# A change to a kernel

A Trainium2 kernel in raw Bass. Each change is traced through the code before it is run; then its result is given, and at the end why.

## The inputs

From the reference program:

~~~python
kernel_name = 'mk_decoder_postln_d1_seqx_r4_3a9f37'
~~~

The reference program's inputs, by name, type and shape:

~~~text
x: float32 [4, 512, 512]
ctx_2048: float32 [4, 512, 512]
L0_attn_Wq: float32 [512, 512]
L0_attn_Wkv_down: float32 [512, 128]
L0_attn_Wk_up: float32 [128, 512]
L0_attn_Wv_up: float32 [128, 512]
L0_xattn_W_qkv: float32 [1536, 512]
L0_xattn_W_o: float32 [512, 512]
L0_xattn_beta_q: float32 []
L0_xattn_beta_k: float32 []
L0_xattn_gate: float32 []
L0_xattn_log_tau: float32 []
L0_ffn_Wg: float32 [8, 512, 512]
L0_ffn_Wu: float32 [8, 512, 512]
L0_ffn_Wd: float32 [8, 512, 512]
L0_ffn_Ga: float32 [2, 512, 64]
L0_ffn_Gb: float32 [2, 64, 512]
L0_ffn_Ua: float32 [2, 512, 64]
L0_ffn_Ub: float32 [2, 64, 512]
L0_ffn_Da: float32 [2, 512, 64]
L0_ffn_Db: float32 [2, 64, 512]
L0_ffn_Wr: float32 [512, 8]
L0_ffn_temperature: float32 [1]
~~~

## The kernel

This version passes the check below. Parts that the changes do not touch are left out, as marked.

~~~python
import math
from contextlib import ExitStack
import numpy as np
import concourse.bass as bass
from concourse import mybir
from concourse.alu_op_type import AluOpType as ALU
ACT = mybir.ActivationFunctionType
AX = mybir.AxisListType.X
F32 = mybir.dt.float32
F16 = mybir.dt.float16
BF16 = mybir.dt.bfloat16
P = 128
B, S, D = 4, 512, 512
H, HD, NOPE = 16, 32, 8
ROPE = HD - NOPE
LAT = 128
E, F, R = 8, 512, 64
NL = 2
TOPK = 54
TT = S // P
DT = D // P
# ... lines 22 to 26 left out
SX = 16.0
SW = 64.0
SQ = 4.0
SV = 16.0
SP = 1024.0
SM = 16.0
SNM = 64.0
# ... lines 34 to 76 stand in the diff
    row.5 turn.4 fold.3 row.6 turn.5 fold.4 row.7 fold.5
# ... lines 78 to 90 stand in the diff
    return [u for u in seq if u[0] not in kinds]
A_FIN = [("res", t) for t in range(TT)] + [("ln", 0)]
# ... lines 93 to 121 left out
B_BANK = {"aT": (3, 0, 2, 3),
# ... lines 123 to 131 left out
B_NEXT = ("wo", "cT", "A", "CW", "xT", "sc")
def bank_before(bank, seq, n, earlier):
    at = lambda u: bank[u[0]][u[1]] if u[0] in bank else None
# ... lines 135 to 158 left out
PART = {1: "A", 5: "E", 6: "A", 2: "D", 7: "A", 3: "E", 4: "C"}
W_BLK = {1: 0, 2: 1, 4: 2, 5: 3, 6: 4, 7: 5, 3: 6}
X_BLK = {1: 0, 2: 1, 3: 3, 5: 4, 7: 5, 6: 6, 4: 7}
M_BLK = {1: 0, 2: 1, 4: 2, 5: 3, 6: 4, 7: 5, 3: 6}
# ... lines 163 to 171 left out
class Chain:
    def __init__(self, eng, sem, base=0):
        self.eng, self.sem, self.base, self.n = eng, sem, base, 0
    def link(self, ins, wait=None):
        self.n += 1
        ins.then_inc(self.sem, 1)
        (wait or self.eng.wait_ge)(self.sem, self.base + self.n)
    def step(self, ins):
        self.n += 1
        ins.then_inc(self.sem, 1)
    def passed(self, wait=None):
        (wait or self.eng.wait_ge)(self.sem, self.base + self.n)
def decoder(nc, a):
    ctx = ExitStack()
    def sem(name):
        return ctx.enter_context(nc.semaphore(name))
    def sb(stack, name, shape, dt=F32):
        return stack.enter_context(nc.sbuf_tensor(name, shape, dt))
    with ctx:
        banks = ctx.enter_context(nc.psum_tensor("banks", [P, 8, 512], F32))
# ... lines 192 to 208 left out
        sa = ctx.enter_context(ExitStack())
        x_in = sb(sa, "x_in", [P, TT, D])
        xT = sb(sa, "xT", [P, 2, DT, S], F16)
        cT = sb(sa, "cT", [P, 2, S], F16)
        wq = sb(sa, "wq", [P, 2, DT, D], F16)
        wkvd = sb(sa, "wkvd", [P, 2, DT, LAT], F16)
        wku = sb(sa, "wku", [P, 2, D], F16)
        wvu = sb(sa, "wvu", [P, 2, D], F16)
        rows = sb(sa, "rows", [P, 4, H, HD])
        turn_a = sb(sa, "turn_a", [P, H, ROPE // 2, 2])
# ... lines 219 to 233 stand in the diff
        rsum = sb(sa, "rsum", [P, G, TT])
# ... lines 235 to 246 stand in the diff
        la_raw = qflat[:, 0:3072].bitcast(F32).rearrange("p (n t r) -> p n t r", n=6, t=4)
        laT = qflat[0:R, 3072:5120].rearrange("p (a h n) -> p a h n", a=2, h=2)
        lb_raw = kflat[:, 0:6144].bitcast(F32).rearrange("p (n d) -> p n d", n=6)
        lb16 = kflat[:, 6144:8192].rearrange("p (a h n) -> p a h n", a=2, h=2)
        sa.close()
# ... lines 252 to 288 left out
        w_fold = nc.dram_tensor("w_fold", (2, 3, D, F), F32, kind="Internal").ap()
        w_loaded = [sem(f"w_loaded{n}") for n in range(4)]
        cossin_loaded = sem("cossin_loaded")
        consts = sem("consts")
# ... lines 293 to 295 left out
        x_loaded = sem("x_loaded")
        res_loaded = sem("res_loaded")
# ... lines 298 to 303 stand in the diff
        cat_hi = sem("cat_hi")
        cat_lo = sem("cat_lo")
# ... lines 306 to 308 left out
        st_ready = sem("st_ready")
        exp_done = sem("exp_done")
        p_hi = sem("p_hi")
        p_lo_pool = sem("p_lo_pool")
        p_lo_dve = sem("p_lo_dve")
        norm_step = sem("norm_step")
        res_read = sem("res_read")
        comb_step = sem("comb_step")
# ... lines 317 to 339 left out
        b_ln = sem("b_ln")
        b_rstd = sem("b_rstd")
# ... lines 342 to 349 stand in the diff
        lora_lo = sem("lora_lo")
        lora_mm = sem("lora_mm")
# ... lines 352 to 381 left out
        def a_bank(u):
            return banks[:, A_BANK[u[0]][u[1]], :]
        def a_count(b, u):
# ... lines 385 to 390 stand in the diff
            return b * 4 + (u[1] + 1)
        def upto(b, u):
# ... lines 393 to 449 left out
        K3 = 3 * HD
        LORA = [("Ga", "Gb"), ("Ua", "Ub"), ("Da", "Db")]
        WN = ["Wg", "Wu", "Wd"]
        block = ctx.enter_context(nc.Block())
        @block.sync
        def _(sp):
            def load_x(dst, b, done):
                sp.dma_start(dst[:, :, :], a["x"][b].rearrange("(t p) d -> p t d", p=P)).then_inc(done, 16)
            load_x(x_in, 0, x_loaded)
# ... lines 459 to 470 stand in the diff
            sp.dma_start(wr_raw[:, :, :], a["Wr"].rearrange("(t p) e -> p t e", p=P)).then_inc(s_loaded, 16)
            for n, name in enumerate(("gate", "beta_q", "beta_k", "log_tau")):
# ... lines 473 to 481 stand in the diff
                sp.wait_ge(lora_added, 4 * (n + 1))
                sp.dma_start(w_fold[n // 3, n % 3].rearrange("(t p) n -> p t n", p=P), w_raw[n])\
# ... lines 484 to 486 left out
            sp.wait_ge(a_drained["v"], a_upto(0, ("v", TT - 1)))
# ... lines 488 to 502 left out
            sp.wait_ge(a_drained["v"], a_upto(B - 1, ("v", TT - 1)))
            move_values(B - 1, 0)
            move_values(B - 1, 1)
            def load_x1(b):
# ... lines 507 to 513 stand in the diff
            load_context(0)
            sp.dma_start(raw_o[:, :, :], a["W_o"].rearrange("(t p) n -> p t n", p=P)).then_inc(bo_loaded, 16)
            sp.wait_ge(res_read, (B - 1) * TT + FREE)
            load_x(x_res, B - 1, res_loaded)
            sp.wait_ge(st_ready, B * H + FREE)
# ... lines 519 to 526 left out
            def load_slice(q):
                e, m, f = SLICES[q]
                src = w_fold[e, m] if e < NL else a[WN[m]][e]
                if m < 2:
                    src = src.rearrange("(t p) (h i n) -> i p t h n", p=P, h=2, i=2)[f]
                    dst = stage[:, q % 2].rearrange("p (t h n) -> p t h n", t=4, h=2)
                else:
                    src = src.rearrange("(h i p) n -> i p h n", h=2, i=2)[f]
# ... lines 535 to 553 left out
        def _(pool):
            for s in [max_done, st_ready, exp_done, p_lo_pool, p_lo_dve, roped, cat_lo, nm_ready, v_moved[0], v_moved[1], comb_done, res_read,
                      att_ready, x2_kept] + \
                    [d[k] for d in (a_ready, a_drained) for k in A_PER] + [d[k] for d in (b_ready, b_drained) for k in B_BANK] + \
                    [b_low[k] for k in COPIED]:
                pool.sem_inc(s, FREE)
            for t in (identf, ident16, identb):
                pool.memset(t[:, :], 0.0).then_inc(consts, 1)
            pool.memset(mask_qk[:, :], 0.0).then_inc(consts, 1)
            pool.memset(mask_kq[:, :], 0.0).then_inc(consts, 1)
# ... lines 564 to 571 stand in the diff
            pool.affine_select(out=mask_qk[:, :], in_=mask_qk[:, :], compare_op=ALU.is_ge, fill=NEG, base=0,
                               pattern=[[-1, P]], channel_multiplier=1).then_inc(consts, 1)
# ... lines 574 to 580 stand in the diff
                               pattern=[[0, H // G], [-1, G], [0, S]], channel_multiplier=1).then_inc(own_rows, 1)
            pool.wait_ge(own_rows, 2)
            pool.wait_ge(cossin_loaded, 16)
            def heads(seq, b, nxt):
                for k, i in seq:
                    if k == "rope":
# ... lines 587 to 590 left out
                        for j, dst in ((0, turn_a), (1, turn_b)):
                            cs = cossin[:, j, t].unsqueeze(1).to_broadcast([P, H, ROPE // 2, 2])
                            nc.gpsimd.tensor_tensor(dst[:, :, :, :], pair, cs, ALU.mult).then_inc(roped, 1)
                        pool.wait_ge(roped, n * 4 + (2 + FREE))
                        half = NOPE + ROPE // 2
                        nc.gpsimd.tensor_tensor(rows[:, i % 4, :, NOPE:half], turn_a[:, :, :, 0], turn_a[:, :, :, 1],
                                                ALU.subtract).then_inc(roped, 1)
# ... lines 598 to 606 stand in the diff
            heads(own_part(A_POOL, A_NEXT), B - 1, None)
            def cross(seq, nxt):
                for k, t in seq:
                    dst = {"cT": cxT, "A": kq, "CW": cw}[k]
                    pool.wait_ge(b_hi[k], count(nxt, (k, t)))
                    nc.gpsimd.tensor_tensor(dst[:, 1, t, :], copyf[:, COPIED[k][t], :], dst[:, 0, t, :], ALU.subtract)\
# ... lines 613 to 696 left out
        def _(pe):
            def three(out, l, r, n, done=None):
                for i in range(n):
                    for j, (x, y) in enumerate(((0, 0), (0, 1), (1, 0))):
                        mm = nc.tensor.matmul(out, l(x, i), r(y, i), start=(i == 0 and j == 0),
                                              stop=(i == n - 1 and j == 2))
# ... lines 703 to 709 stand in the diff
                        continue
                    u = (k, i)
                    own = nxt if k in A_NEXT else b
                    if k in A_BANK:
                        bank, done = a_bank(u), a_ready[A_KIND.get(k, k)]
                        v, before = bank_before(A_BANK, seq, n, earlier)
                        if v is not None:
                            of = nxt if v[0] in A_NEXT else b
                            pe.wait_ge(a_drained[A_KIND.get(v[0], v[0])], a_upto(of - 1 if before else of, v))
                    if k == "xT":
                        if i == 0:
                            pe.wait_ge(x_loaded, own * 16 + 16)
                        for t in range(TT):
                            mm = nc.tensor.transpose(bank[:, t * P:(t + 1) * P], x_in[:, t, i * P:(i + 1) * P], identf[:, :])
# ... lines 724 to 728 left out
                    elif k == "row":
# ... lines 730 to 735 left out
                        else:
                            if i == 1:
                                pe.wait_ge(w_lo, 4)
                                pe.wait_ge(a_drained["c"], a_upto(own, ("c", 0)))
                            three(bank, lambda x, j: cT[:, x, ts], lambda y, j: wku[:, y, :], 1, done)
                    elif k == "v":
# ... lines 742 to 760 stand in the diff
                            nc.tensor.matmul(max_ps[:, o:o + w], qcT[0:K3, i, t * P:(t + 1) * P], kcT[0:K3, i, 0:w],
                                             start=True, stop=False)
                            mm = nc.tensor.matmul(max_ps[:, o + w - P:o + w], identb[:, :], mask_qk[:, :],
                                                  start=False, stop=True)
                        mm.then_inc(max_ready, 1)
                    elif k in ("mT", "mTn"):
                        pe.wait_ge(nm_ready, own * (H // G) + (i + 1 + FREE))
                        out = bank.bitcast(F16)
                        for t in range(TT):
                            mm = nc.tensor.transpose(out[:, t * P:(t + 1) * P], nm16[:, t, :], ident16[:, :])
                        mm.then_inc(done, 1)
                    elif k == "bk":
                        if i == 0:
                            pe.wait_ge(own_rows, 2)
                        if i % G == 0:
                            pe.wait_ge(a_drained["mT"], a_upto(own, ("mT", i // G)))
                        pe.wait_ge(exp_done, own * H + (i + FREE))
                        for t in range(TT):
                            w = S - t * P
                            o = OFF[TT - t]
                            nc.tensor.matmul(st_ps[:, o:o + w], kcT[0:K3 + G, i, t * P:(t + 1) * P],
                                             qcT[0:K3 + G, i, t * P:S], start=True, stop=False)
# ... lines 783 to 802 stand in the diff
                    mm = nc.tensor.transpose(banks[0:R, 4 + n % 2, t * P:(t + 1) * P], la_raw[:, n, t, :], identf[:, :])
                mm.then_inc(la_turned, 1)
            def low_rank(n):
                pe.wait_ge(lora_lo, 2 * (n + 1))
                for t in range(4):
                    ts = slice(t * P, (t + 1) * P)
# ... lines 809 to 811 left out
            for u in A_START_PE:
                if u[0] == "turn":
                    turn_factor(u[1])
                elif u[0] == "fold":
                    low_rank(u[1])
# ... lines 817 to 826 stand in the diff
                heads(A_PE, b, b + 1, A_PE)
# ... lines 828 to 834 stand in the diff
                    u = (k, t)
                    own = nxt if k in B_NEXT else b
                    if k in B_BANK:
                        v, before = bank_before(B_BANK, seq, n, earlier)
                        if v is not None:
                            of = nxt if v[0] in B_NEXT else b
                            pe.wait_ge(b_drained[v[0]], upto(of - 1 if before else of, v))
                        bank = b_bank(u)
                    if k == "cT":
                        if t == 0:
                            pe.wait_ge(ctx_loaded, own * 16 + 16)
                        for i in range(4):
                            mm = nc.tensor.transpose(bank[:, i * P:(i + 1) * P], c_raw[:, i, t * P:(t + 1) * P], identf[:, :])
                        mm.then_inc(b_ready[k], 1)
                    elif k == "wo":
                        if t == 0:
                            pe.wait_ge(bo_loaded, 16)
                        for i in range(4):
                            mm = nc.tensor.transpose(bank[:, i * P:(i + 1) * P], raw_o[:, i, t * P:(t + 1) * P], identf[:, :])
# ... lines 854 to 913 left out
            for r, (kind, n, f) in enumerate(C_ROUNDS):
                e, p = n // 2, n % 2
                for m, x in STEPS:
# ... lines 917 to 928 left out
                    if kind == "in":
# ... lines 930 to 933 left out
                        mm = product(banks[:, bank, :], lambda h, i: w16[x][:, f, h, W_BLK[m], i], lambda h, i: xc[:, p, h, X_BLK[m], i],
                                     2, first, True)
                    else:
# ... lines 937 to 940 left out
                        for t in range(2):
                            ts = slice((2 * x + t) * P, (2 * x + t + 1) * P)
                            mm = product(banks[:, bank, t * 256:(t + 1) * 256], lambda h, i: mid16[:, (2 * n + i) % 3, h, M_BLK[m], ts],
                                         lambda h, i: wd16[:, h, D_BLK[m], i], 2, first and t == 0, t == 1)
                    mm.then_inc(c_mm, 1)
        @block.scalar
# ... lines 947 to 953 stand in the diff
                    own = nxt if k in A_NEXT else b
                    was = None if b is None else b - 1
                    if k in ("xT", "c", "row", "v", "pv"):
                        act.wait_ge(a_ready[k], a_upto(own, u))
# ... lines 958 to 961 left out
                    elif k == "c":
                        act.wait_ge(a_ready["v"], a_upto(own - 1, ("v", TT - 1)))
                        scaled(cT[:, 0, :], a_bank(u), 1.0 / SW).then_inc(a_hi[k], 1)
                    elif k == "row":
                        act.wait_ge(cat_lo, own * (2 * TT) + (i - 3 + FREE))
                        scaled(rows[:, i % 4], a_bank(u).rearrange("p (h n) -> p h n", h=H), SQ / (SX * SW))\
                            .then_inc(a_drained[k], 1)
                    elif k == "v":
# ... lines 970 to 987 stand in the diff
                        g = own * H + i
                        act.wait_ge(exp_done, g + (1 + FREE))
                        act.wait_ge(a_ready["pv"], g + (FREE - 1))
                        scaled(phi[:, i % 2, :], pf[:, i % 2, :], 1.0).then_inc(p_hi, 1)
# ... lines 992 to 998 stand in the diff
                        nc.scalar.activation(lnv[:, 0:TT], mv[:, 0:TT, 1], ACT.Ln, bias=eps[:, 0:1]).then_inc(ln_done, 1)
                        act.wait_ge(ln_done, was + 1)
# ... lines 1001 to 1010 stand in the diff
                act.wait_ge(la_turned, n + 1)
                scaled(laT[:, n % 2, 0, :], banks[0:R, 4 + n % 2, :], SW).then_inc(lora_hi, 1)
            for u in A_START_ACT:
                if u[0] == "fold":
# ... lines 1015 to 1017 left out
                else:
                    heads([u], None, 0)
            heads(own_part(A_ACT, ("res", "ln")), 0, 1)
# ... lines 1021 to 1027 stand in the diff
            heads(last[at:], B - 1, None)
            act.wait_ge(s_loaded, 96)
            nc.scalar.activation(coef[:, 4:5], coef[:, 0:1], ACT.Exp, scale=-1.0).then_inc(coef_act, 1)
            nc.scalar.activation(coef[:, 5:6], coef[:, 3:4], ACT.Exp).then_inc(coef_act, 1)
            scaled(wr16[:, :, 0:E], wr_raw[:, :, :], SW).then_inc(wr_step, 1)
# ... lines 1033 to 1194 left out
        @block.vector
        def _(dve):
# ... lines 1197 to 1203 stand in the diff
            def refine(chain, n0, n1):
                y, t, v = rstd[:, n0:n1], nwt[:, n0:n1], mv[:, n0:n1, 1]
                chain.link(tt_(t, y, y, ALU.mult))
                chain.link(stt(out=t, in0=v, scalar=EPS, in1=t, op0=ALU.add, op1=ALU.mult))
                chain.link(ts_(t, t, -0.5, 1.5, ALU.mult, ALU.add))
                chain.link(tt_(y, y, t, ALU.mult))
            def heads(seq, b, nxt):
                for k, i in seq:
                    u = (k, i)
                    own = nxt if k in A_NEXT else b
                    if k in ("xT", "c", "v"):
                        dve.wait_ge(a_hi[k], a_count(own, u))
                        if k == "xT":
                            ins = low(xT[:, 1, i, :], a_bank(u), xT[:, 0, i, :], SX)
# ... lines 1218 to 1236 stand in the diff
                        g = own * H + i
                        if i % G == 0:
                            dve.wait_ge(nm_ready, own * (H // G) + (i // G + FREE))
# ... lines 1240 to 1244 left out
                        if i % G == G - 1:
                            dve.wait_ge(max_done, g * 4 + (4 + FREE))
                            dve.wait_ge(a_ready["mT"], own * (H // G) + (i // G + FREE))
                            ts_(nm16[:, :, K3:K3 + G], nmf[:, :, :], 1.0 / SNM, None, ALU.mult).then_inc(nm_ready, 1)
                    elif k in ("mT", "mTn"):
                        dve.wait_ge(a_ready["mT"], a_upto(own, u))
                        dve.wait_ge(st_ready, (own - 1) * H + (i * G + G + FREE))
                        src = a_bank(u).bitcast(F16)[K3:K3 + G, 0:S]
# ... lines 1253 to 1270 stand in the diff
                        dve.wait_ge(comb_done, b * (H // G) + FREE)
                        dve.wait_ge(res_loaded, was * 16 + 16)
                        row = resid[:, was * TT + i, :]
                        stt(out=row, in0=att[:, i, :], scalar=1.0 / SV, in1=x_res[:, i, :], op0=ALU.mult, op1=ALU.add)\
# ... lines 1275 to 1278 left out
                    elif k == "ln":
# ... lines 1280 to 1283 left out
                        for t in range(TT):
                            row = resid[:, was * TT + t, :]
# ... lines 1286 to 1547 left out
            for r, (kind, n, f) in enumerate(C_ROUNDS):
# ... lines 1549 to 1558 left out
                else:
                    add(r, n)
# ... lines 1561 to 1563 left out
            moments(2)
# ... lines 1565 to 1571 stand in the diff
COEF_STEPS = 7
# ... lines 1573 to 1602 left out
~~~

## The check

Each version is built for the chip and then run in the instruction-level simulator with its race detector on. The run must end, and the outputs must be finite and agree with the reference within bounds. A version can fail by a data race, a semaphore race, a deadlock, NaN or inf, wrong values, a read of memory that it has not written, or a refusal by the build. The simulator fills memory that was never written with NaN and refuses most reads of bytes that still belong to an earlier tile.

## Change 1, to the kernel above

~~~diff
--- before.py
+++ after.py
@@ -34,43 +34,45 @@
 G = 4
 TRI = sum((i + 1) * P for i in range(TT))
 OFF = {4: 0, 3: 512, 1: 896, 2: 1024}
-A_NEXT = ("xT", "c", "row", "rope", "rhi", "rlo", "v", "cat0", "bqn", "maxn", "mTn")
+A_NEXT = ("xT", "c", "row", "rope", "rhi", "rlo", "v", "q0", "k0", "bqn", "maxn", "mTn")
 A_KIND = {"mTn": "mT"}
-A_PER = {"xT": DT, "c": 1, "row": 2 * TT, "v": TT, "cat0": 2 * TT, "cat1": 2 * TT, "mT": H // G, "pv": H}
+A_PER = {"xT": DT, "c": 1, "row": 2 * TT, "v": TT, "q0": TT, "k0": TT, "q1": TT, "k1": TT, "mT": H // G, "pv": H}
 A_BANK = {"xT": (6, 7, 6, 7),
-          "cat1": (6, 7, 6, 7, 7, 7, 6, 6),
+          "q1": (6, 6, 7, 6),
+          "k1": (7, 7, 7, 6),
           "row": (6, 7, 7, 7, 6, 7, 6, 7),
           "c": (6,),
           "pv": (7, 7, 7, 7, 6, 6, 7, 6, 6, 6, 7, 7, 7, 7, 7, 7),
           "mT": (None, 6, 7, 7),
           "v": (6, 6, 6, 6),
-          "cat0": (6, 7, 6, 6, 7, 7, 7, 6),
+          "q0": (6, 6, 7, 7),
+          "k0": (7, 6, 7, 6),
           "mTn": (6,)}
 def steps(text):
     return [(k, int(i)) for k, i in (word.split(".") for word in text.split())]
 A_PE = steps("""
-    xT.0 xT.1 bk.0 bq.5 cat1.0 cat1.1 xT.2 xT.3 bk.1 cat1.2 bq.6 cat1.3 row.0 cat1.4 bk.2 cat1.5 c.0 pv.0 bq.7
-    cat1.6 row.1 bk.3 cat1.7 row.2 mT.1 bq.8 pv.1 v.0 row.3 bk.4 bq.9 pv.2 row.4 bq.10 v.1 pv.3 bq.11 bk.5 v.2
-    row.5 bq.12 row.6 bk.6 mT.2 pv.4 bq.13 row.7 bk.7 cat0.0 bq.14 cat0.1 pv.5 bk.8 cat0.2 pv.6 cat0.3 bk.9
-    cat0.4 bq.15 pv.7 cat0.5 bk.10 pv.8 cat0.6 cat0.7 bk.11 mT.3 pv.9 bqn.0 bk.12 pv.10 bqn.1 bk.13 pv.11 bk.14
+    xT.0 xT.1 bk.0 bq.5 q1.0 k1.0 xT.2 xT.3 bk.1 q1.1 bq.6 k1.1 row.0 q1.2 bk.2 k1.2 c.0 pv.0 bq.7
+    q1.3 row.1 bk.3 k1.3 row.2 mT.1 bq.8 pv.1 v.0 row.3 bk.4 bq.9 pv.2 row.4 bq.10 v.1 pv.3 bq.11 bk.5 v.2
+    row.5 bq.12 row.6 bk.6 mT.2 pv.4 bq.13 row.7 bk.7 q0.0 bq.14 k0.0 pv.5 bk.8 q0.1 pv.6 k0.1 bk.9
+    q0.2 bq.15 pv.7 k0.2 bk.10 pv.8 q0.3 k0.3 bk.11 mT.3 pv.9 bqn.0 bk.12 pv.10 bqn.1 bk.13 pv.11 bk.14
     pv.12 bqn.2 bk.15 pv.13 bqn.3 v.3 pv.14 mTn.0 bqn.4 pv.15
 """)
 A_ACT = steps("""
-    xT.0 xT.1 exp.0 xT.2 xT.3 exp.1 hi.0 hi.1 row.0 exp.2 c.0 pv.0 hi.2 row.1 rhi.0 exp.3 row.2 rhi.1 pv.1 hi.3
+    xT.0 xT.1 exp.0 k1.0 xT.2 xT.3 exp.1 hi.0 k1.1 hi.1 row.0 k1.2 exp.2 c.0 pv.0 hi.2 row.1 k1.3 rhi.0 exp.3 row.2 rhi.1 pv.1
     row.3 v.0 exp.4 rhi.2 hi.4 pv.2 row.4 rhi.3 v.1 ln.0 pv.3 v.2 row.5 exp.5 rhi.4 hi.5 row.6 rhi.5 exp.6 pv.4
-    hi.6 row.7 exp.7 rhi.6 pv.5 hi.7 exp.8 pv.6 hi.8 rhi.7 exp.9 pv.7 hi.9 exp.10 pv.8 hi.10 exp.11 hi.11 pv.9
-    exp.12 pv.10 hi.12 exp.13 pv.11 hi.13 exp.14 pv.12 hi.14 exp.15 pv.13 hi.15 v.3 pv.14 pv.15
+    hi.6 row.7 exp.7 rhi.6 k0.0 pv.5 exp.8 pv.6 k0.1 hi.8 rhi.7 exp.9 pv.7 k0.2 hi.9 exp.10 pv.8 hi.10 k0.3 exp.11 pv.9
+    exp.12 pv.10 hi.12 exp.13 pv.11 hi.13 exp.14 pv.12 hi.14 exp.15 pv.13 v.3 pv.14 pv.15
 """)
 A_DVE = steps("""
-    xT.0 xT.1 cat1.0 cat1.1 max.5 xT.2 xT.3 cat1.2 res.0 cat1.3 lo.0 cat1.4 max.6 cat1.5 res.1 c.0 lo.1 cat1.6
-    max.7 cat1.7 res.2 mT.1 rlo.0 lo.2 max.8 lo.3 rlo.1 v.0 max.9 rlo.2 res.3 max.10 v.1 lo.4 rlo.3 max.11 v.2
-    ln.0 max.12 rlo.4 mT.2 lo.5 max.13 lo.6 cat0.0 rlo.5 cat0.1 max.14 cat0.2 lo.7 comb.0 cat0.3 cat0.4 max.15
-    lo.8 rlo.6 cat0.5 rlo.7 lo.9 cat0.6 cat0.7 lo.10 mT.3 maxn.0 lo.11 comb.1 lo.12 maxn.1 comb.2 lo.13 maxn.2
-    lo.14 maxn.3 v.3 lo.15 mTn.0 maxn.4 comb.3
+    xT.0 xT.1 q1.0 max.5 xT.2 xT.3 q1.1 res.0 lo.0 q1.2 max.6 res.1 c.0 q1.3
+    max.7 res.2 mT.1 rlo.0 max.8 rlo.1 v.0 max.9 rlo.2 res.3 max.10 v.1 lo.4 rlo.3 max.11 v.2
+    ln.0 max.12 rlo.4 mT.2 max.13 lo.6 q0.0 rlo.5 max.14 q0.1 comb.0 q0.2 max.15
+    lo.8 rlo.6 rlo.7 q0.3 mT.3 maxn.0 comb.1 lo.12 maxn.1 comb.2 maxn.2
+    lo.14 maxn.3 v.3 mTn.0 maxn.4 comb.3
 """)
 A_POOL = steps("""
-    lo.0 rope.0 lo.1 rope.1 lo.2 rope.2 rope.3 lo.3 rope.4 lo.4 rope.5 lo.5 rope.6 lo.6 rope.7 lo.7 lo.8 lo.9
-    lo.10 lo.11 lo.12 lo.13 lo.14 lo.15
+    rope.0 lo.1 rope.1 lo.2 rope.2 rope.3 rope.4 rope.5 lo.5 rope.6 rope.7 lo.9
+    lo.10 lo.13
 """)
 A_START_PE = steps("""
     xT.0 xT.1 xT.2 xT.3 turn.0 turn.1 row.0 c.0 row.1 fold.0 row.2 v.0 row.3 turn.2 fold.1 row.4 v.1 turn.3 fold.2 v.2
@@ -78,13 +80,16 @@
 """)
 A_START_ACT = steps("""
     fold.0 fold.1 row.0 c.0 row.1 rhi.0 row.2 rhi.1 row.3 v.0 fold.2 rhi.2 row.4 rhi.3 v.1 fold.3 v.2 row.5 rhi.4 fold.4
-    row.6 rhi.5 fold.5 row.7 rhi.6 rhi.7 v.3
+    row.6 rhi.5 fold.5 row.7 rhi.6 rhi.7 k0.0 k0.1 k0.2 k0.3 v.3
 """)
 A_START_DVE = steps("""
     half.0 half.1 c.0 rlo.0 rlo.1 fold.0 v.0 rlo.2 half.2 fold.1 v.1 rlo.3 half.3 fold.2 v.2 rlo.4 half.4 fold.3 rlo.5
-    half.5 fold.4 fold.5 cat0.0 cat0.1 cat0.2 cat0.3 cat0.4 rlo.6 cat0.5 rlo.7 cat0.6 cat0.7 maxn.0 maxn.1 maxn.2
+    half.5 fold.4 fold.5 q0.0 q0.1 q0.2 rlo.6 rlo.7 q0.3 maxn.0 maxn.1 maxn.2
     maxn.3 v.3 mTn.0 maxn.4
 """)
+LOW_DVE = (0, 4, 6, 8, 12, 14)
+LOW_POOL = (1, 2, 5, 9, 10, 13)
+HALVED = sorted(LOW_DVE + LOW_POOL)
 def next_part(seq, kinds):
     return [u for u in seq if u[0] in kinds]
 def own_part(seq, kinds):
@@ -219,15 +224,19 @@
         turn_b = sb(sa, "turn_b", [P, H, ROPE // 2, 2])
         cossin = sb(sa, "cossin", [P, 2, TT, ROPE // 2, 2])
         cat = sb(sa, "cat", [P, 2 * TT, H, 3, HD], F16)
-        vnext = sb(sa, "vnext", [P, H, TT, 66], F16)
+        vnext = sb(sa, "vnext", [P, H, TT, HD + 1])
+        vnext_halved = vnext[:, 0:H - G].rearrange("p h t n -> p (h t n)").bitcast(F16).rearrange("p (h t n) -> p h t n", h=H - G, t=TT)
+        vnext_whole = vnext[:, H - G:H]
         nm16 = sb(sa, "nm16", [P, TT, P], F16)
         qcT = sb(sa, "qcT", [P, H, S], F16)
         kcT = sb(sa, "kcT", [P, H, S], F16)
-        vcat = sb(sa, "vcat", [P, H, TT, 66], F16)
+        vcat = sb(sa, "vcat", [P, H, TT, HD + 1])
+        vcat_halved = vcat[:, 0:H - G].rearrange("p h t n -> p (h t n)").bitcast(F16).rearrange("p (h t n) -> p h t n", h=H - G, t=TT)
         pf = sb(sa, "pf", [P, 2, TRI])
         phi = sb(sa, "phi", [P, 2, TRI], F16)
         plo = sb(sa, "plo", [P, 2, TRI], F16)
-        osb = sb(sa, "osb", [P, 2, G, TT, 65])
+        osb = sb(sa, "osb", [P, 2, G, TT, HD + 1])
+        raw_small = sb(sa, "raw_small", [P, 1024])
         nmf = sb(sa, "nmf", [P, TT, G])
         mask_qk = sb(sa, "mask_qk", [P, P], BF16)
         mask_kq = sb(sa, "mask_kq", [P, P], BF16)
@@ -235,12 +244,11 @@
         x_res = sb(sa, "x_res", [P, TT, D])
         att = sb(sa, "att", [P, TT, D])
         raw_wq = pf[:, :, :].rearrange("p a n -> p (a n)")[:, 0:DT * D].rearrange("p (t n) -> p t n", t=DT)
-        raw_osb = osb[:, :, :, :, :].rearrange("p a h t n -> p (a h t n)")
-        raw_kvd = raw_osb[:, 0:DT * LAT].rearrange("p (t n) -> p t n", t=DT)
-        raw_ku = raw_osb[:, 512:1024]
-        raw_vu = raw_osb[:, 1024:1536]
+        raw_kvd = osb[:, :, :, :, :].rearrange("p a h t n -> p (a h t n)")[:, 0:DT * LAT].rearrange("p (t n) -> p t n", t=DT)
+        raw_ku = raw_small[:, 0:512]
+        raw_vu = raw_small[:, 512:1024]
         w_top = sb(sa, "w_top", [P, 3, 4, 512])
-        w_cat = vcat[:, :, :, :].rearrange("p h t n -> p (h t n)").bitcast(F32)[:, 0:2048].rearrange("p (t n) -> p t n", t=4)
+        w_cat = vcat[:, :, :, :].rearrange("p h t n -> p (h t n)")[:, 0:2048].rearrange("p (t n) -> p t n", t=4)
         w_raw = [w_cat, w_top[:, 0], w_top[:, 1], w_top[:, 2], x_res[:, :, :], att[:, :, :]]
         qflat = qcT[:, :, :].rearrange("p h s -> p (h s)")
         kflat = kcT[0:R, :, :].rearrange("p h s -> p (h s)")
@@ -298,6 +306,7 @@
         a_ready = {k: sem(f"a_{k}_ready") for k in A_PER}
         a_hi = {k: sem(f"a_{k}_hi") for k in ("xT", "c", "v")}
         a_drained = {k: sem(f"a_{k}_drained") for k in A_PER}
+        v_whole = sem("v_whole")
         v_moved = [sem(f"v_moved{k}") for k in range(2)]
         comb_done = sem("comb_done")
         roped = sem("roped")
@@ -342,8 +351,7 @@
         x2_written = sem("x2_written")
         x1_fetched = sem("x1_fetched")
         x2_kept = sem("x2_kept")
-        la_loaded = [sem(f"la{n}_loaded") for n in range(6)]
-        lb_loaded = [sem(f"lb{n}_loaded") for n in range(6)]
+        factors_loaded = [sem(f"factors{n}_loaded") for n in range(6)]
         wf_loaded = [sem(f"wf{n}_loaded") for n in range(6)]
         la_turned = sem("la_turned")
         lora_hi = sem("lora_hi")
@@ -385,6 +393,13 @@
             return b * A_PER[A_KIND.get(u[0], u[0])] + (u[1] + 1)
         def a_upto(b, u):
             return b * A_PER[A_KIND.get(u[0], u[0])] + (u[1] + 1 + FREE)
+        def place(i):
+            return i % G * G + i // G
+        def wait_low(eng, b, i):
+            if i in LOW_DVE:
+                eng.wait_ge(p_lo_dve, b * len(LOW_DVE) + (LOW_DVE.index(i) + 1 + FREE))
+            elif i in LOW_POOL:
+                eng.wait_ge(p_lo_pool, b * len(LOW_POOL) + (LOW_POOL.index(i) + 1 + FREE))
         def b_bank(u):
             return banks[:, B_BANK[u[0]][u[1]], :]
         def count(b, u):
@@ -459,12 +474,14 @@
             sp.dma_start(raw_wq, a["Wq"].rearrange("(t p) n -> p t n", p=P)).then_inc(w_loaded[0], 16)
             sp.dma_start(raw_kvd, a["Wkv"].rearrange("(t p) n -> p t n", p=P)).then_inc(w_loaded[1], 16)
             sp.dma_start(raw_ku, a["Wku"]).then_inc(w_loaded[2], 16)
-            sp.dma_start(raw_vu, a["Wvu"]).then_inc(w_loaded[3], 16)
+            for j in range(G):
+                sp.dma_start(raw_vu[:, j * P:(j + 1) * P].rearrange("p (g n) -> p g n", g=G),
+                             a["Wvu"].rearrange("p (g j n) -> j p g n", g=G, j=G)[j]).then_inc(w_loaded[3], 16)
             sp.dma_start(cossin[:, :, :, :, :], a["cossin"]).then_inc(cossin_loaded, 16)
             for n in range(6):
                 la, lb = (a[name][n // 3] for name in LORA[n % 3])
-                sp.dma_start(la_raw[:, n], la.rearrange("(t p) r -> p t r", p=P)).then_inc(la_loaded[n], 16)
-                sp.dma_start(lb_raw[:, n], lb).then_inc(lb_loaded[n], 16)
+                sp.dma_start(la_raw[:, n], la.rearrange("(t p) r -> p t r", p=P)).then_inc(factors_loaded[n], 16)
+                sp.dma_start(lb_raw[:, n], lb).then_inc(factors_loaded[n], 16)
                 if n % 2:
                     for k in (n - 1, n):
                         sp.dma_start(w_raw[k], a[WN[k % 3]][k // 3].rearrange("(t p) n -> p t n", p=P)).then_inc(wf_loaded[k], 16)
@@ -473,9 +490,9 @@
                 sp.dma_start(coef[:, n:n + 1], a[name].partition_broadcast(P)).then_inc(s_loaded, 16)
             sp.dma_start(temp[:, 0:1], a["temperature"].partition_broadcast(P)).then_inc(s_loaded, 16)
             def move_values(b, half):
-                heads = slice(half * 8, half * 8 + 8)
+                dst, src = (v[:, :, :, :].rearrange("p (j g) t n -> p j g (t n)", j=G)[:, :, 2 * half:2 * half + 2] for v in (vcat, vnext))
                 sp.wait_ge(a_ready["pv"], a_upto(b - 1, ("pv", half * 8 + 7)))
-                sp.dma_start(vcat[:, heads], vnext[:, heads]).then_inc(v_moved[half], 16)
+                sp.dma_start(dst, src).then_inc(v_moved[half], 16)
             sp.wait_ge(a_ready["xT"], a_upto(0, ("xT", DT - 1)))
             load_x(x_in, 1, x_loaded)
             def store_fold(n):
@@ -507,7 +524,8 @@
                 sp.dma_start(x1row[:, :, :], resid[:, bass.ds(b * TT, TT), :]).then_inc(x1_fetched, 16)
             def load_context(b):
                 sp.dma_start(c_raw[:, :, :], a["ctx"][b].rearrange("(t p) d -> p t d", p=P)).then_inc(ctx_loaded, 16)
-            sp.wait_ge(a_ready["cat1"], a_upto(B - 1, ("cat1", 2 * TT - 1)))
+            for k in ("q1", "k1"):
+                sp.wait_ge(a_ready[k], a_upto(B - 1, (k, TT - 1)))
             for half in range(2):
                 sp.wait_ge(v_moved[half], B * 16 + FREE)
             sp.dma_start(raw_q[:, :, :], a["W_qkv"][0:D].rearrange("(t p) n -> p t n", p=P)).then_inc(bq_loaded, 16)
@@ -564,8 +582,9 @@
             pool.memset(eps[:, :], EPS).then_inc(consts, 1)
             pool.memset(negc[:, :], -GOLDEN_CENTER).then_inc(consts, 1)
             pool.memset(nm16[:, :, :], 0.0).then_inc(consts, 1)
-            pool.memset(vnext[:, :, :, 64:66], 1.0).then_inc(consts, 1)
-            pool.wait_ge(consts, 9)
+            pool.memset(vnext_halved[:, :, :, HD:HD + 2], 1.0).then_inc(consts, 1)
+            pool.memset(vnext_whole[:, :, :, HD:HD + 1], 1.0).then_inc(consts, 1)
+            pool.wait_ge(consts, 10)
             for t in (identf, ident16, identb):
                 pool.affine_select(out=t[:, :], in_=t[:, :], compare_op=ALU.not_equal, fill=1.0, base=0,
                                    pattern=[[-1, P]], channel_multiplier=1).then_inc(consts, 1)
@@ -574,7 +593,7 @@
             pool.affine_select(out=mask_kq[:, :], in_=mask_kq[:, :], compare_op=ALU.is_ge, fill=NEG, base=0,
                                pattern=[[1, P]], channel_multiplier=-1).then_inc(consts, 1)
             own_row = kcT[K3:K3 + G, :, :].rearrange("p (g j) n -> p g j n", j=G)
-            pool.wait_ge(consts, 14)
+            pool.wait_ge(consts, 15)
             pool.memset(kcT[K3:K3 + G, :, :], 0.0).then_inc(own_rows, 1)
             pool.wait_ge(own_rows, 1)
             pool.affine_select(out=own_row, in_=own_row, compare_op=ALU.not_equal, fill=SNM, base=0,
@@ -598,9 +617,8 @@
                         nc.gpsimd.tensor_tensor(rows[:, i % 4, :, half:HD], turn_b[:, :, :, 1], turn_b[:, :, :, 0],
                                                 ALU.add).then_inc(roped, 1)
                     elif k == "lo":
-                        pool.wait_ge(p_hi, b * H + (i + 1))
-                        nc.gpsimd.tensor_tensor(plo[:, i % 2, 0:POOL_COLS], pf[:, i % 2, 0:POOL_COLS],
-                                                phi[:, i % 2, 0:POOL_COLS], ALU.subtract).then_inc(p_lo_pool, 1)
+                        pool.wait_ge(p_hi, b * len(HALVED) + (HALVED.index(i) + 1))
+                        nc.gpsimd.tensor_tensor(plo[:, i % 2, :], pf[:, i % 2, :], phi[:, i % 2, :], ALU.subtract).then_inc(p_lo_pool, 1)
             heads(next_part(A_POOL, A_NEXT), None, 0)
             with pool.Fori(0, B - 1) as b:
                 heads(A_POOL, b, b + 1)
@@ -703,7 +721,7 @@
                 if done is not None:
                     mm.then_inc(done, 1)
                 return mm
-            pe.wait_ge(consts, 14)
+            pe.wait_ge(consts, 15)
             def heads(seq, b, nxt, earlier, first=0, end=None):
                 for n, (k, i) in enumerate(seq[:end]):
                     if n < first:
@@ -742,19 +760,22 @@
                         if i == 0:
                             pe.wait_ge(a_drained["c"], a_upto(own, ("c", 0)))
                         three(bank, lambda x, j: cT[:, x, i * P:(i + 1) * P], lambda y, j: wvu[:, y, :], 1, done)
-                    elif k in ("cat0", "cat1"):
-                        pe.wait_ge(cat_lo, own * (2 * TT) + (i + 1 + FREE))
+                    elif k in ("q0", "k0", "q1", "k1"):
+                        row = 2 * i + (k[0] == "k")
+                        pe.wait_ge(cat_lo, own * (2 * TT) + (row + 1 + FREE))
                         out = bank.bitcast(F16)
                         for j in range(8):
-                            src = cat[:, i, (k == "cat1") * 8 + j].rearrange("p a n -> p (a n)")
+                            src = cat[:, row, (k[1] == "1") * 8 + j].rearrange("p a n -> p (a n)")
                             mm = nc.tensor.transpose(out[0:K3, j * P:(j + 1) * P], src, ident16[:, :])
                         mm.then_inc(done, 1)
                     elif k in ("bq", "bqn"):
                         pe.wait_ge(max_done, (own * H + i) * 4 + FREE)
                         if k == "bqn" and i == 0:
-                            pe.wait_ge(a_drained["cat0"], a_upto(own, ("cat0", 2 * TT - 1)))
+                            for name in ("q0", "k0"):
+                                pe.wait_ge(a_drained[name], a_upto(own, (name, TT - 1)))
                         if k == "bq" and i == 8:
-                            pe.wait_ge(a_drained["cat1"], a_upto(own, ("cat1", 2 * TT - 1)))
+                            for name in ("q1", "k1"):
+                                pe.wait_ge(a_drained[name], a_upto(own, (name, TT - 1)))
                         for t in range(TT):
                             w = (t + 1) * P
                             o = OFF[t + 1]
@@ -783,20 +804,25 @@
                             mm = nc.tensor.matmul(st_ps[:, o:o + P], identb[:, :], mask_kq[:, :], start=False, stop=True)
                         mm.then_inc(st_ready, 1)
                     elif k == "pv":
-                        pe.wait_ge(p_lo_pool, own * H + (i + 1 + FREE))
-                        pe.wait_ge(p_lo_dve, own * H + (i + 1 + FREE))
+                        wait_low(pe, own, i)
+                        if i not in HALVED:
+                            pe.wait_ge(exp_done, own * H + (i + 1 + FREE))
                         if i % 8 == 0:
                             pe.wait_ge(v_moved[i // 8], own * 16 + (16 + FREE))
                         for q in range(TT):
-                            out = bank[:, q * 65:(q + 1) * 65]
+                            out = bank[:, q * (HD + 1):(q + 1) * (HD + 1)]
                             for t in range(q + 1):
                                 o = OFF[TT - t] + (q - t) * P
-                                for x, w in enumerate((phi, plo)):
-                                    mm = nc.tensor.matmul(out, w[:, i % 2, o:o + P], vcat[:, i, t, 0:65],
-                                                          start=(t == 0 and x == 0), stop=(t == q and x == 1))
+                                if i not in HALVED:
+                                    mm = nc.tensor.matmul(out, pf[:, i % 2, o:o + P], vcat[:, place(i), t, :], start=t == 0, stop=t == q)
+                                    continue
+                                high, low = vcat_halved[:, place(i), t, 0:HD + 1], vcat_halved[:, place(i), t, HD + 2:2 * HD + 2]
+                                nc.tensor.matmul(out, phi[:, i % 2, o:o + P], high, start=t == 0, stop=False)
+                                nc.tensor.matmul(out[:, 0:HD], phi[:, i % 2, o:o + P], low, start=False, stop=False)
+                                mm = nc.tensor.matmul(out, plo[:, i % 2, o:o + P], high, start=False, stop=t == q)
                         mm.then_inc(done, 1)
             def turn_factor(n):
-                pe.wait_ge(la_loaded[n], 16)
+                pe.wait_ge(factors_loaded[n], 32)
                 if n >= 2:
                     pe.wait_ge(lora_lo, 2 * (n - 1))
                 for t in range(4):
@@ -817,10 +843,10 @@
                 else:
                     at = next_part(A_PE, A_NEXT).index(u)
                     heads(next_part(A_PE, A_NEXT), None, 0, [], at, at + 1)
-            at = next_part(A_PE, A_NEXT).index(("cat0", 0))
+            at = next_part(A_PE, A_NEXT).index(("q0", 0))
             pe.wait_ge(lora_added, 24)
             heads(next_part(A_PE, A_NEXT), None, 0, [], at)
-            for k in ("xT", "c", "row", "v", "cat0"):
+            for k in ("xT", "c", "row", "v", "q0", "k0"):
                 pe.wait_ge(a_drained[k], a_upto(0, (k, A_PER[k] - 1)))
             pe.wait_ge(a_drained["mT"], a_upto(0, ("mT", 0)))
             with pe.Fori(0, B - 1) as b:
@@ -828,7 +854,7 @@
             heads(own_part(A_PE, A_NEXT), B - 1, B, A_PE)
             pe.wait_ge(max_done, B * H * 4 + FREE)
             pe.wait_ge(exp_done, B * H + FREE)
-            for k in ("cat1", "mT", "pv"):
+            for k in ("q1", "k1", "mT", "pv"):
                 pe.wait_ge(a_drained[k], a_upto(B - 1, (k, A_PER[k] - 1)))
             def cross(seq, b, nxt, earlier):
                 for n, (k, t) in enumerate(seq):
@@ -947,7 +973,7 @@
         def _(act):
             def scaled(out, in_, scale):
                 return nc.scalar.activation(out, in_, ACT.Copy, scale=scale)
-            act.wait_ge(consts, 14)
+            act.wait_ge(consts, 15)
             def heads(seq, b, nxt):
                 for k, i in seq:
                     u = (k, i)
@@ -970,18 +996,29 @@
                         if i == 0:
                             act.wait_ge(v_moved[0], own * 16 + FREE)
                             act.wait_ge(v_moved[1], own * 16 + FREE)
-                        scaled(vnext[:, :, i, 0:HD], a_bank(u).rearrange("p (h n) -> p h n", h=H), SV / (SX * SW))\
-                            .then_inc(a_hi[k], 1)
+                        src = a_bank(u).rearrange("p (h n) -> p h n", h=H)
+                        scaled(vnext_whole[:, :, i, 0:HD], src[:, H - G:H], SV / (SX * SW)).then_inc(v_whole, 1)
+                        scaled(vnext_halved[:, :, i, 0:HD], src[:, 0:H - G], SV / (SX * SW)).then_inc(a_hi[k], 1)
+                    elif k in ("k0", "k1"):
+                        act.wait_ge(a_ready[k], a_upto(own, u))
+                        half = int(k[1])
+                        if i == 0:
+                            act.wait_ge(st_ready, (own - 1) * H + (8 * half + 8 + FREE))
+                        scaled(kcT[0:K3, half * 8:half * 8 + 8, i * P:(i + 1) * P],
+                               a_bank(u).bitcast(F16)[0:K3, :].rearrange("p (h n) -> p h n", h=8), 1.0).then_inc(a_drained[k], 1)
                     elif k == "rhi":
                         act.wait_ge(roped, own * (8 * TT) + (4 * (i + 1) + FREE))
-                        act.wait_ge(a_ready["cat1"], a_upto(own - 1, ("cat1", i)))
+                        act.wait_ge(a_ready["qk"[i % 2] + "1"], a_upto(own - 1, ("qk"[i % 2] + "1", i // 2)))
                         dst = cat[:, i, :, 0:2] if i % 2 == 0 else cat[:, i, :, 0:3:2]
                         scaled(dst, rows[:, i % 4].unsqueeze(2).to_broadcast([P, H, 2, HD]), 1.0).then_inc(cat_hi, 1)
                     elif k == "exp":
                         g = own * H + i
                         act.wait_ge(st_ready, g + (1 + FREE))
-                        act.wait_ge(p_lo_pool, g + (FREE - 1))
-                        act.wait_ge(p_lo_dve, g + (FREE - 1))
+                        of, before = (own, i - 2) if i >= 2 else (own - 1, i + H - 2)
+                        if before in HALVED:
+                            wait_low(act, of, before)
+                        else:
+                            act.wait_ge(a_ready["pv"], a_upto(of, ("pv", before)))
                         nc.scalar.activation(pf[:, i % 2, :], st_ps[:, 0:TRI], ACT.Exp,
                                              scale=1.0 / (SQ * SQ * math.sqrt(HD))).then_inc(exp_done, 1)
                     elif k == "hi":
@@ -992,7 +1029,7 @@
                     elif k == "pv":
                         if i % G == 0:
                             act.wait_ge(comb_done, own * (H // G) + (i // G - 1 + FREE))
-                        scaled(osb[:, i // G % 2, i % G], a_bank(u)[:, 0:TT * 65].rearrange("p (t n) -> p t n", t=TT), 1.0)\
+                        scaled(osb[:, i // G % 2, i % G], a_bank(u)[:, 0:TT * (HD + 1)].rearrange("p (t n) -> p t n", t=TT), 1.0)\
                             .then_inc(a_drained[k], 1)
                     elif k == "ln":
                         act.wait_ge(var_ready, was * TT + TT)
@@ -1001,10 +1038,10 @@
                         nc.scalar.activation(rstd[:, 0:TT], lnv[:, 0:TT], ACT.Exp, scale=-0.5).then_inc(rstd_ready, 1)
             heads(next_part(A_ACT, A_NEXT)[:DT], None, 0)
             for n, (w, raw) in enumerate(((wq, raw_wq), (wkvd, raw_kvd), (wku, raw_ku), (wvu, raw_vu))):
-                act.wait_ge(w_loaded[n], 16)
+                act.wait_ge(w_loaded[n], 16 if n < 3 else 16 * G)
                 scaled(w[:, 0], raw, SW).then_inc(w_hi, 1)
             def factor_halves(n):
-                act.wait_ge(lb_loaded[n], 16)
+                act.wait_ge(factors_loaded[n], 32)
                 if n >= 2:
                     act.wait_ge(lora_mm, 4 * (n - 1))
                 scaled(lb16[:, n % 2, 0, :], lb_raw[:, n], SW).then_inc(lora_hi, 1)
@@ -1021,7 +1058,7 @@
             with act.Fori(1, B - 1) as b:
                 heads(A_ACT, b, b + 1)
             last = own_part(A_ACT, A_NEXT)
-            at = last.index(("hi", 13))
+            at = last.index(("hi", 14))
             heads(last[:at], B - 1, None)
             act.wait_ge(bq_loaded, 16)
             scaled(wqw[:, 0], raw_q[:, :, :], SW).then_inc(bw_hi, 1)
@@ -1197,7 +1234,7 @@
             ts_, tt_, stt = nc.vector.tensor_scalar, nc.vector.tensor_tensor, nc.vector.scalar_tensor_tensor
             def low(out, src, hi, scale):
                 return stt(out=out, in0=src, scalar=scale, in1=hi, op0=ALU.mult, op1=ALU.subtract)
-            dve.wait_ge(consts, 14)
+            dve.wait_ge(consts, 15)
             def wait_apart(signal, value):
                 dve.wait_ge(signal, value)
                 dve.sem_inc(passed, 1)
@@ -1218,19 +1255,20 @@
                         elif k == "c":
                             ins = low(cT[:, 1, :], a_bank(u), cT[:, 0, :], 1.0 / SW)
                         else:
-                            ins = low(vnext[:, :, i, HD:2 * HD], a_bank(u).rearrange("p (h n) -> p h n", h=H),
-                                      vnext[:, :, i, 0:HD], SV / (SX * SW))
+                            dve.wait_ge(v_whole, a_count(own, u))
+                            ins = low(vnext_halved[:, :, i, HD + 2:2 * HD + 2], a_bank(u).rearrange("p (h n) -> p h n", h=H)[:, 0:H - G],
+                                      vnext_halved[:, :, i, 0:HD], SV / (SX * SW))
                         ins.then_inc(a_drained[k], 1)
                     elif k == "rlo":
                         dve.wait_ge(cat_hi, own * (2 * TT) + (i + 1))
                         dst = cat[:, i, :, 2] if i % 2 == 0 else cat[:, i, :, 1]
                         tt_(dst, rows[:, i % 4], cat[:, i, :, 0], ALU.subtract).then_inc(cat_lo, 1)
-                    elif k in ("cat0", "cat1"):
-                        half = int(k == "cat1")
+                    elif k in ("q0", "q1"):
+                        half = int(k[1])
                         dve.wait_ge(a_ready[k], a_upto(own, u))
                         if i == 0:
                             dve.wait_ge(st_ready, (own - 1) * H + (8 * half + 8 + FREE))
-                        nc.vector.tensor_copy((qcT, kcT)[i % 2][0:K3, half * 8:half * 8 + 8, i // 2 * P:(i // 2 + 1) * P],
+                        nc.vector.tensor_copy(qcT[0:K3, half * 8:half * 8 + 8, i * P:(i + 1) * P],
                                               a_bank(u).bitcast(F16)[0:K3, :].rearrange("p (h n) -> p h n", h=8))\
                             .then_inc(a_drained[k], 1)
                     elif k in ("max", "maxn"):
@@ -1253,18 +1291,16 @@
                         nc.vector.tensor_copy(qcT[K3:K3 + G, i * G:(i + 1) * G, :], src.unsqueeze(1).to_broadcast([G, G, S]))\
                             .then_inc(a_drained["mT"], 1)
                     elif k == "lo":
-                        dve.wait_ge(p_hi, own * H + (i + 1))
-                        tt_(plo[:, i % 2, POOL_COLS:TRI], pf[:, i % 2, POOL_COLS:TRI], phi[:, i % 2, POOL_COLS:TRI],
-                            ALU.subtract).then_inc(p_lo_dve, 1)
+                        dve.wait_ge(p_hi, own * len(HALVED) + (HALVED.index(i) + 1))
+                        tt_(plo[:, i % 2, :], pf[:, i % 2, :], phi[:, i % 2, :], ALU.subtract).then_inc(p_lo_dve, 1)
                     elif k == "comb":
-                        chain = Chain(dve, comb_step, own * (2 * H // G) + 2 * i)
+                        chain = Chain(dve, comb_step, own * (H // G) + i)
                         dve.wait_ge(comb_done, own * (H // G) + (i + FREE))
                         dve.wait_ge(a_drained["pv"], a_upto(own, ("pv", i * G + G - 1)))
                         src = osb[:, i % 2]
                         o4 = att[:, :, i * P:(i + 1) * P].rearrange("p t (h n) -> p h t n", h=G)
-                        chain.link(nc.vector.reciprocal(rsum[:, :, :], src[:, :, :, 64]))
-                        chain.link(tt_(o4, src[:, :, :, 0:HD], src[:, :, :, HD:2 * HD], ALU.add))
-                        tt_(o4, o4, rsum[:, :, :].unsqueeze(3).to_broadcast([P, G, TT, HD]), ALU.mult).then_inc(comb_done, 1)
+                        chain.link(nc.vector.reciprocal(rsum[:, :, :], src[:, :, :, HD]))
+                        tt_(o4, src[:, :, :, 0:HD], rsum[:, :, :].unsqueeze(3).to_broadcast([P, G, TT, HD]), ALU.mult).then_inc(comb_done, 1)
                     elif k == "res":
                         was = b - 1
                         chain = Chain(dve, norm_step, was * A_NORM + i)
@@ -1565,7 +1601,6 @@
             moments(3)
             final_norm(1)
 FREE = 16
-POOL_COLS = 896
 A_NORM = TT + 4
 TOP_STEPS = 1 + 2 * ((TOPK - 1) // 8)
 B_STEPS = 3 * TT + 4
~~~

### Trace

**1. Hunks.**
- Schedules: `cat0/cat1` split into `q0,k0,q1,k1` on banks 6/7; `hi` and `lo` lists thinned; `LOW_DVE`, `LOW_POOL`, `HALVED` added.
- Buffers: `vnext`/`vcat` become fp32 `[P,16,4,33]` with fp16 views; `osb` is 33 wide; `raw_small` holds `raw_ku/raw_vu`; `w_cat` loses its bitcast.
- Semaphores: `v_whole` added; `la/lb_loaded` merged into `factors_loaded`.
- Helpers `place`, `wait_low`.
- SP: `Wvu` in four permuted DMAs; `move_values` strided; tail waits on `q1,k1`.
- Pool: two ones-memsets; `consts` 10/15; full-width `lo`.
- PE: q/k transposes; `pv` in fp32 or three fp16 matmuls.
- ACT: `v` in two copies; `k0/k1` drain; new `exp` waits; `wqw` copy before `hi.14`.
- DVE: `v`, `q`, `lo`, `comb` adjusted; `POOL_COLS` removed.

**2. Space and views.** `vnext` is 16·4·66·2 = 8448 B before and 16·4·33·4 = 8448 B after. `osb` falls from 8320 to 4224 B and `raw_small` adds 4096 B, so later addresses stay put. `raw_kvd` needs 512 of 1056 elements; `w_cat` needs 2048 of 2112. The halved view has 66 fp16 per (h,t): high 0:32, ones 32:34, low 34:66. All 66 are written, by ACT, Pool and DVE. Places 12..15 get 0:32 from ACT and column 32 from Pool. Semaphores change by +2+1−6.

**3. Head permutation.** Does `place` match `Wvu`? Destination column j·128+g·32+n takes source head 4g+j, and `place(4g+j)` = 4j+g. Examples: head 1→4, 3→12, 14→11, 15→15. Heads with i%4=3 land in 12..15, and exactly 3,7,11,15 are absent from `HALVED`. `move_values` half 0 copies g=0,1, heads 0..7, after `pv.7` of batch b−1; half 1 copies heads 8..15 after `pv.15`. PE waits `v_moved[i // 8]` at i=0 and 8. The mapping holds.

**4. Counts.** `consts`: 3+2+3+2 = 10, plus 5 selects = 15. `w_loaded[3]` waits 64 for four DMAs and `factors_loaded[n]` waits 32 for two; both are full totals, so no partial sum meets them. `A_ACT` has hi.0,1,2,4,5,6,8,9,10,12,13,14, the order of `HALVED`, 12 per batch. DVE `lo` is 0,4,6,8,12,14 and Pool `lo` is 1,2,5,9,10,13, matching their tuples. `comb` links once, base `own*4+i`. Batch-0 edges: `exp.0` waits −6+6+16 = 16; `exp.1` waits −16+16+16 = 16; `k1.0` waits 16; `rhi.7` waits −4+4+16 = 16. All equal `FREE`, and `a_ready`/`a_drained` are preloaded over `A_PER`. `v_whole` uses `a_count`, without `FREE`, and is not preloaded.

**5. `pf`, `phi`, `plo`.** PE now reads `pf` for whole heads; can `exp` overwrite it? `exp.5` waits `a_ready["pv"]` for `pv.3`, `exp.13` for `pv.11`, `exp.1` for the previous `pv.15`. `pv.3` waits `exp_done` at 4+FREE before reading. For a halved predecessor, `wait_low` covers `lo.(i−2)`, which itself waited for `hi.(i−2)`. `hi.i` waits `g + (FREE - 1)`, that is `pv.(i−2)`. For `hi.5` the last reader of slot 1 was `pv.1`; the Trainium skill, "PSUM — Partial Sum Buffer", states that matmuls complete in program order, so `pv.3` done implies `pv.1` done. `lo.i` writes `plo` after `hi.i`, hence after those readers.

**6. PSUM.** Interleaved, `q1/k1` give 6,7,6,7,7,7,6,6 and `q0/k0` give 6,7,6,6,7,7,7,6, the old sequences. Both ACT `v` copies read one bank; DVE waits `a_hi` and `v_whole` before reading it, and `a_drained["v"]` follows both. In `pv`, q uses columns 33q..33q+33, at most 132. `start=t == 0` clears the bank's bits only after group q−1 has ended, then sets columns 0..32; the 32-column matmul and the `plo` matmul accumulate. Column 32 collects phi·1 + plo·1, the denominator read at `src[..., HD]`. The body of `bank_before` is left out.

**7. `kcT` written by ACT.** `k0.0` waits `st_ready` for `bk.7` of the running batch; `k1.0` waits for `bk.15` of the previous one. `bq.5..7` precede `bk.7` on PE, and `bq.15` precedes `bk.15`. Readers `bqn.0` and `bq.8` wait both drains. At start-up `lb_raw` shares heads 0..11 of `kcT`; `pe.wait_ge(lora_added, 24)` stands before `q0.0`, and ACT waits `a_ready["k0"]`. `rhi.i` waits for the transpose of row i: `rhi.3` for `k1.1`, row 3.

**8. Cycles?** Walking the tight places:
- `q1.2` (bank 7) needs ACT `k1.1`, behind `exp.1` and `hi.0`, which need only `bk.1` and old `pv`s.
- `pv.0` (7) needs `k1.2` drained, placed before `exp.2`, and DVE `lo.0`, placed before `q1.2`.
- ACT `k1.3` needs PE past `bk.3` (`exp.2` done) and DVE `q1.3` after `c.0`.
- `exp.3` needs Pool `lo.1`, behind `rope.0`, fed by the earlier `row.0`. `exp.4` needs `lo.2`, behind `rope.1`.
- `exp.9` waits `pv.7`. PE passes `q0.2` (ACT `pv.6` earlier) and `bq.15` (`max.14` earlier), and bank 6 needs `k0.1`, which precedes `exp.9`.
- `k0.3` needs `rlo.7`; `rhi.7` precedes `exp.9`, and DVE `lo.8` needs the earlier `hi.8`.
- `exp.13` waits `pv.11`, bank 7, drained by ACT `pv.10` just before.
- `hi.14` waits `pv.12`, which needs `lo.12` behind `comb.1` (`pv.7` drained).
- Start-up: DVE `q0.2` needs PE's bank 7, drained by ACT `k0.0` after `rhi.7`. `row.7` waits `cat_lo` 4+FREE, `rlo.3`, which precedes `q0.0`. The waits inside `rope` are left out.
- Tail: `bq_loaded` depends on `q1.3`, `k1.3` and both moves, all well before `hi.14`.

Each wait points backwards.

**9. Operands and values.** The whole-head matmul has both operands fp32 in SBUF and an fp32 output of 33 columns. The halved ones are fp16 at element-aligned offsets 0 and 34. ACT reads PSUM as fp16 and writes SBUF partitions 0:96, an exact copy at scale 1.0. Pool `lo` touches SBUF only. DVE `low` has one PSUM input. The product phi·hi + phi·lo + plo·hi drops only plo·lo, a second-order term. `comb` keeps `chain.link` between the reciprocal and its use; the removed add takes only its own link with it. `raw_ku/raw_vu` are filled by DMA before `w_loaded` releases ACT. The second-phase buffers that reuse this space are left out.

**10. Weighing.** No printed line gives a certain or a possible fault. The riskiest new access is PE's fp32 read of `pf` against the `exp` two heads later, closed by `act.wait_ge(a_ready["pv"], a_upto(of, ("pv", before)))`. Residual risk lies in the omitted overlays of the next phase and in the builder's view of the fp32 matmul. The version should pass.

Verdict before the run: it passes the check (chance of passing: 82 in 100).

### Result

The version passed the check. It also gave the right result on a Trainium2 chip.

## Why change 1 passed

A near version read memory that it had not written, or went out of bounds:

~~~text
RuntimeError: Attempt to read data for sbuf tensor vnext (id: 33) accessed memory that's partially uninitialized
~~~

From that version to this one (the hunks that bear on the fault; 2 others are left out):

~~~diff
--- before.py
+++ after.py
@@ -225,12 +225,12 @@
         cossin = sb(sa, "cossin", [P, 2, TT, ROPE // 2, 2])
         cat = sb(sa, "cat", [P, 2 * TT, H, 3, HD], F16)
-        vnext = sb(sa, "vnext", [P, H, TT, 66], F16)
-        vnext_halved = vnext[:, 0:H - G]
-        vnext_whole = vnext[:, H - G:H].rearrange("p h t n -> p (h t n)").bitcast(F32).rearrange("p (h t n) -> p h t n", h=G, t=TT)
+        vnext = sb(sa, "vnext", [P, H, TT, HD + 1])
+        vnext_halved = vnext[:, 0:H - G].rearrange("p h t n -> p (h t n)").bitcast(F16).rearrange("p (h t n) -> p h t n", h=H - G, t=TT)
+        vnext_whole = vnext[:, H - G:H]
         nm16 = sb(sa, "nm16", [P, TT, P], F16)
         qcT = sb(sa, "qcT", [P, H, S], F16)
         kcT = sb(sa, "kcT", [P, H, S], F16)
-        vcat = sb(sa, "vcat", [P, H, TT, 66], F16)
-        vcat_whole = vcat[:, :, :, :].rearrange("p h t n -> p (h t n)").bitcast(F32).rearrange("p (h t n) -> p h t n", h=H, t=TT)
+        vcat = sb(sa, "vcat", [P, H, TT, HD + 1])
+        vcat_halved = vcat[:, 0:H - G].rearrange("p h t n -> p (h t n)").bitcast(F16).rearrange("p (h t n) -> p h t n", h=H - G, t=TT)
         pf = sb(sa, "pf", [P, 2, TRI])
         phi = sb(sa, "phi", [P, 2, TRI], F16)
@@ -583,5 +583,5 @@
             pool.memset(negc[:, :], -GOLDEN_CENTER).then_inc(consts, 1)
             pool.memset(nm16[:, :, :], 0.0).then_inc(consts, 1)
-            pool.memset(vnext_halved[:, :, :, HD:HD + 1], 1.0).then_inc(consts, 1)
+            pool.memset(vnext_halved[:, :, :, HD:HD + 2], 1.0).then_inc(consts, 1)
             pool.memset(vnext_whole[:, :, :, HD:HD + 1], 1.0).then_inc(consts, 1)
             pool.wait_ge(consts, 10)
~~~

The most fragile place is the new layout of `vnext`. `move_values` copies whole `(t n)` rows with `sp.dma_start(dst, src)`, so every byte of each 132-byte (head, t) block needs a writer, including bytes that no matmul reads. In the halved view of 66 fp16, ACT writes `0:HD`, DVE writes `HD + 2:2 * HD + 2` (34 to 65), and PE reads only `0:HD + 1` and the low part. Element 33 is padding. The line that covers it is `pool.memset(vnext_halved[:, :, :, HD:HD + 2], 1.0)`, which fills 32 and 33.

The near version set only `HD:HD + 1`, leaving element 33 unwritten in 12·4 = 48 blocks per partition. Its message names `vnext` as "partially uninitialized". The instruction is not named; the reader is likely the `move_values` DMA. The rule comes from the message and the check: a plain DMA's read of unwritten SBUF bytes is refused even when nothing uses them. The kernel before the change was protected by `vnext[:, :, :, 64:66]`, which completed its 66 elements. The near version also declared `vnext` as fp16; whether that alone matters is not run. The padding would likely be harmless on a chip (not run).

The orderings hold too, such as `act.wait_ge(a_ready["pv"], a_upto(of, ("pv", before)))` before `exp` overwrites `pf`.

The trace in hindsight. The forecast was right. Step 2 decided it: "All 66 are written", with ones at 32:34, which is the line the near version lacked. Step 10 named the `pf` read as riskiest rather than this padding. Step 2 is false in "Semaphores change by +2+1−6": `A_PER` grows from 8 to 10 keys and feeds both `a_ready` and `a_drained`, so the change is +4+1−6 = −1. Steps 6, 8 and 9 rested on left-out lines: the body of `bank_before`, the waits inside `rope`, and the second-phase overlays. The pass settles the overlays for the checker and shows that the build accepts the fp32 matmul; the chip run gave the right result.

To carry over. When a packed buffer gets a new layout with padding and a DMA copies it in whole rows, list a writer for every element of a block, including those that no compute instruction reads.
